# A change to a kernel

A Trainium2 kernel in raw Bass. Each change is traced through the code before it is run; then its result is given, and at the end why.

## The inputs

From the reference program:

~~~python
kernel_name = 'mk_adaln_d2_jaxref_r8_750dd2'
~~~

The reference program's inputs, by name, type and shape:

~~~text
L0_attn_x: float32 [16, 256, 128]
L0_attn_A: float32 [16]
L0_attn_W_b: float32 [16, 128]
L0_attn_b_b: float32 [16]
L0_attn_W_c: float32 [128, 16]
L0_attn_b_c: float32 [128]
L0_attn_D: float32 [128]
L0_attn_W_t: float32 [1, 128]
L0_attn_b_t: float32 [1]
L0_attn_W_o: float32 [128, 128]
L0_attn_b_o: float32 [128]
L0_ffn_gate_weight: float32 [8, 128]
L0_ffn_gate_up_proj: float32 [8, 256, 128]
L0_ffn_down_proj: float32 [8, 128, 128]
L0_ffn_similarity_matrix: float32 [8, 8]
L0_c: float32 [16, 128]
L0_wmod: float32 [128, 768]
L1_attn_w_q: float32 [128, 128]
L1_attn_w_k: float32 [128, 128]
L1_attn_w_v: float32 [128, 128]
L1_attn_w_o: float32 [128, 128]
L1_attn_rel_emb: float32 [65, 8]
L1_ffn_Wr1: float32 [128, 32]
L1_ffn_br1: float32 [32]
L1_ffn_Wr2: float32 [32, 8]
L1_ffn_br2: float32 [8]
L1_ffn_Ws1: float32 [128, 512]
L1_ffn_bs1: float32 [512]
L1_ffn_Ws2: float32 [512, 128]
L1_ffn_bs2: float32 [128]
L1_ffn_We1: float32 [8, 128, 512]
L1_ffn_be1: float32 [8, 512]
L1_ffn_We2: float32 [8, 512, 128]
L1_ffn_be2: float32 [8, 128]
L1_c: float32 [16, 128]
L1_wmod: float32 [128, 768]
~~~

## The kernel

This version passes the check below. Parts that the changes do not touch are left out, as marked.

~~~python
from contextlib import ExitStack
import concourse.bass as bass
from concourse import mybir
F32 = mybir.dt.float32
BF16 = mybir.dt.bfloat16
U32 = mybir.dt.uint32
ALU = mybir.AluOpType
ACT = mybir.ActivationFunctionType
AX = mybir.AxisListType.X
P = 128
B, S, D = 16, 256, 128
TOK = B * S
NT = TOK // P
CH = 512
NC = TOK // CH
TPC = CH // P
N = 16
H, HD = 16, 8
REL = 32
EPS = 1e-5
NEG = -1e18
E = 8
# ... lines 23 to 25 left out
THRESHOLD = 0.7
RANK_AT = 0
NP = B // 2
HS = 2 * H
X0 = 160
QB = X0 + P
RING = 3
VW = HD + 1
LOWEST = -3e38
W1W = I1 + I1 + KB1 + D
OB = I1 + I1 + KB1
GT = 256
UT = 4
NG = (2 * TOK + E * (GT - 1)) // GT
FULL = (NG - 1) // UT
LAST = NG - FULL * UT
RW = D + 1
KT = TOK // GT
def build(nc, A, out):
    ctx = ExitStack()
    with ctx:
        def sb(name, shape, dt=F32):
            return ctx.enter_context(nc.sbuf_tensor("sb_" + name, shape, dt))
        def sem(name):
            return ctx.enter_context(nc.semaphore(name))
        bank = [ctx.enter_context(nc.psum_tensor(f"bank{i}", [P, 512], F32)) for i in range(8)]
        def scratch(name, shape, dt=F32):
            return nc.dram_tensor(name, shape, dt).ap()
        X = sb("X", [P, NT, D])
        GATE = sb("GATE", [P, 2, B, D])
        ident = sb("ident", [P, P])
        identb = sb("identb", [P, P], BF16)
        ones = sb("ones", [P, P])
        cT = sb("cT", [P, 2, B])
        scT = sb("scT", [P, 2, B])
        MOD = sb("MOD", [P, 2, 6, B])
        GG = sb("GG", [B, 4, D])
        GT1 = sb("GT1", [B, 4, D])
        ST = sb("ST", [P, NT, 6])
        MV = sb("MV", [P, NT, 2])
        RSTD = sb("RSTD", [P, NT])
        SD = sb("SD", [P, NT])
        XN = sb("XN", [P, 2, TPC, D])
        epsc = sb("epsc", [P, 1])
        TMP = sb("TMP", [P, 2, CH])
        ARENA = 154 * 1024 // 4
        arena = sb("arena", [P, ARENA])
        class Region:
            def __init__(self, at=0):
                self.at = at
            def take(self, n, dt=F32):
                words = n if dt == F32 else (n + 1) // 2
                v = arena[:, self.at:self.at + words]
                self.at += words
                assert self.at <= ARENA, self.at * 4
                return v if dt == F32 else v.bitcast(BF16)
        R = Region()
        hT = R.take(TOK)
        ACC = R.take(NT * D).rearrange("p (t d) -> p t d", t=NT)
        dense_base = R.at
        R = Region(dense_base)
        wmod = R.take(2 * 6 * D).rearrange("p (l n) -> p l n", l=2)
# ... lines 88 to 97 left out
        ZM = R.take(8 * D).rearrange("p (b o) -> p b o", b=8)
        EZ = R.take(2 * S).rearrange("p (h t) -> p h t", h=2)
        SIG = R.take(2 * S).rearrange("p (h t) -> p h t", h=2)
        AE = R.take(2 * S).rearrange("p (h t) -> p h t", h=2)
        BU = R.take(2 * S).rearrange("p (h t) -> p h t", h=2)
        HSC = R.take(2 * S).rearrange("p (h t) -> p h t", h=2)
        scan_end = R.at
        R = Region(dense_base)
# ... lines 106 to 108 left out
        NE = NT * E
        def table(n=NE):
            return R.take(n)
# ... lines 112 to 116 left out
        MM = table(E * E).rearrange("p (i j) -> p i j", i=E)
        WD = R.take(NE).rearrange("p (e t) -> p e t", e=E)
# ... lines 119 to 121 left out
        SG = R.take(2 * CH).rearrange("p (s n) -> p s n", s=2)
# ... lines 123 to 125 left out
        R = Region(moe_base)
# ... lines 127 to 133 left out
        ME, IN, EX = [R.take(NE).rearrange("p (e t) -> p e t", e=E) for _ in range(3)]
# ... lines 135 to 139 left out
        ROWS = [R.take(NT * RW).rearrange("p (t n) -> p t n", t=NT) for _ in range(2)]
# ... lines 141 to 144 left out
        R = Region(moe_units)
        HMT = R.take(2 * KB1 * GT).rearrange("p (s k n) -> p s k n", s=2, k=KB1)
        XR = R.take(UT * 2 * RW).rearrange("p (s r n) -> p s r n", s=UT, r=2)
        rid = R.take(UT * 2).rearrange("p (s r) -> p s r", s=UT).bitcast(U32)
        XT = R.take(2 * GT).rearrange("p (s n) -> p s n", s=2)
        YS = R.take(UT * GT).rearrange("p (s r n) -> p s r n", s=UT, r=2)
        YG = [r.rearrange("p t n -> p (t n)")[:, 0:NT * D].rearrange("p (t n) -> p t n", t=NT) for r in ROWS]
        R = Region(dense_base)
# ... lines 153 to 158 left out
        QR = R.take(2 * CH).rearrange("p (s n) -> p s n", s=2)
        KR = R.take(2 * CH).rearrange("p (s n) -> p s n", s=2)
        HI = R.take(4 * CH, BF16).rearrange("p (s w n) -> p s w n", s=2, w=2)
        LO = R.take(4 * CH, BF16).rearrange("p (s w n) -> p s w n", s=2, w=2)
        VT = R.take(2 * TPC * H * VW).rearrange("p (s t n) -> p s t n", s=2, t=TPC)
        before_attention = max(R.at, scan_end, moe0_end)
        R = Region(0)
        BH = R.take(HS * QB, BF16).rearrange("p (h q) -> p h q", h=HS)
        BL = R.take(HS * QB, BF16).rearrange("p (h q) -> p h q", h=HS)
# ... lines 168 to 171 left out
        QG = R.take(HS * S, BF16).rearrange("p (h q) -> p h q", h=HS)
        KG = R.take(HS * S, BF16).rearrange("p (h q) -> p h q", h=HS)
        relk = R.take(X0 * HD).rearrange("p (x d) -> p x d", d=HD)
        GTf = R.take(X0 + P)
        GTB = R.take(X0 + P, BF16)
# ... lines 177 to 180 left out
        NM = R.take(2 * 32, BF16).rearrange("p (c n) -> p c n", c=2)
        VS = R.take(TPC * H * VW).rearrange("p (t h v) -> p t h v", t=TPC, h=H)
        CTS = R.take(2 * CH).rearrange("p (s n) -> p s n", s=2)
        RS = R.take(HS * 64).rearrange("p (h i) -> p h i", h=HS)
        half_mask = R.take(1)
        attn_end = R.at
        R = Region(0)
        C1 = R.take(TOK)
        R1 = R.take(TOK)
        R = Region(early)
        DN = R.take(CH)
        DR = R.take(CH)
        DN7, DR7 = R.take(CH), R.take(CH)
        CX = R.take(2 * CH).rearrange("p (s n) -> p s n", s=2)
# ... lines 195 to 199 left out
        vD = scratch("v_rows", [TOK, H * VW])
        cD = scratch("context", [H * VW, TOK])
        rD = scratch("context_rel", [P, TOK])
        xsD = scratch("dispatched_rows", [NG * GT, RW])
        yD = scratch("expert_results", [2 * TOK + NG * GT // 8, D])
        s_const = sem("s_const")
        s_x = [sem(f"s_xin{c}") for c in range(NC)]
        s_set = sem("s_set")
        s_cm = sem("s_cm")
        s_mod = sem("s_mod")
        s_gg = sem("s_gg")
        s_gst = sem("s_gst")
        s_gld = sem("s_gld")
# ... lines 213 to 263 left out
        s_mx = sem("s_mx")
        s_mc = sem("s_mc")
        s_tm = sem("s_tm")
        s_nm = sem("s_nm")
        s_mr = sem("s_mr")
        s_r2 = sem("s_r2")
        s_ex = sem("s_ex")
        s_pv = sem("s_pv")
        s_pe = sem("s_pe")
        s_rl = sem("s_rl")
        s_re = sem("s_re")
        s_cst = [sem("s_cst0"), sem("s_cst1")]
        s_rst = sem("s_rst")
        s_cin = [sem("s_cin0"), sem("s_cin1")]
# ... lines 278 to 308 left out
        def chunk(ap, c):
            return ap[:, c * CH:(c + 1) * CH]
        def wait(eng, s, v):
            if isinstance(v, int) and v <= 0:
                return
            eng.wait_ge(s, v)
        @block.sync
        def _(sp):
            n = [0]
            def const(dst, src):
                sp.dma_start(dst, src).then_inc(s_const, 16)
                n[0] += 1
            for c in range(NC):
                sp.dma_start(X[:, c * TPC:(c + 1) * TPC, :],
                             A["x"][c * CH:(c + 1) * CH, :].rearrange("(t p) d -> p t d", p=P)).then_inc(s_x[c], 16)
            const(cT[:, :, :], A["cT"])
            const(wmod[:, :, :], A["wmod"])
            const(ident[:, :], A["ident"])
            const(WBpad[:, 112:128], A["wbT"])
            const(WTpad[:, 112:128], A["wt16"])
            const(Wcr[:, :], A["wc8"])
            const(WoT[:, :], A["woT0"])
            const(small[:, 0:1], A["bb8"])
            const(small[:, 1:2], A["A8"])
            const(small[:, 2:3], A["bt"])
            const(small[:, 3:4], A["Dv"])
            const(bcol[:, :], A["bc"])
            const(borow[0:1, :], A["bo"])
            const(blockmask[:, :], A["blockmask"])
            assert n[0] == 14
            half = NG * GT // 8
            for x in range(8):
                sp.dma_start(xsD[x * half:(x + 1) * half, :], A["padding"]).then_inc(s_pad, 16)
            for dst, src in ((relk[:, :, :], A["relk"]), (GTf[0:25, :], A["gt"]), (rel0r[:, :], A["rel0r"]),
                             (rel0c[0:25, :], A["rel0c"]), (half_mask[0:25, :], A["lowrows"])):
                sp.dma_start(dst, src).then_inc(s_tab, 16)
# ... lines 345 to 355 left out
            def w0_load(e, k):
                sp.dma_start(W0[:, k, :], A["w0"][e]).then_inc(s_w[0][k], 16)
# ... lines 358 to 369 left out
            def load_pair(i, first):
                at = i * CH
                if not first:
                    sp.wait_ge(s_r2, i * 24)
                for dst, src in ((QG, qD), (KG, kD)):
                    sp.dma_start(dst[0:3 * HD, :, :].rearrange("p (h s) q -> p h (s q)", h=H),
                                 src[:, :, bass.ds(at, CH)].rearrange("h r t -> r h t")).then_inc(s_in, 16)
                sp.dma_start(QG[25:26, :, :], A["zerorow"]).then_inc(s_in, 16)
# ... lines 378 to 393 left out
            def load_values(i, first):
                if not first:
                    sp.wait_ge(s_pv, i * 4)
                sp.dma_start(VS[:, :, :, :].rearrange("p t h v -> p t (h v)"),
                             vD[bass.ds(i * CH, CH), :].rearrange("(t p) n -> p t n", p=P)).then_inc(s_vin, 16)
            def move_maxima(i):
                sp.wait_ge(s_nm, i + 1)
                for g in range(2):
                    sp.dma_start(QG[25:26, g * H:(g + 1) * H, :].rearrange("o h q -> o (h q)"),
                                 NM[:, g, :]).then_inc(s_mr, 16)
            def store_values(i):
                for w in range(4):
                    s, hb = w // 2, w % 2
                    sp.wait_ge(s_pe, i * 4 + w + 1)
                    at = i * CH + s * S
                    for j in range(4):
                        src = CTS[32 * j:32 * j + VW, w % 2, :].rearrange("v (g q) -> v g q", g=2)
                        sp.dma_start(
                            cD.rearrange("(g j v) t -> j v g t", g=4, j=4)[j, :, 2 * hb:2 * hb + 2, bass.ds(at, S)],
                            src).then_inc(s_cst[w % 2], 16)
            def store_relative(i):
                sp.wait_ge(s_re, i * 4 + 4)
                for s in range(2):
                    for j in range(4):
                        sp.dma_start(
                            rD.rearrange("(h d) t -> d h t", h=H)[:, :, bass.ds(i * CH + s * S + 64 * j, 64)],
                            RS[32 * j:32 * j + HD, :, :].rearrange("d (h s) i -> d h s i", s=2)[:, :, s, :]
                        ).then_inc(s_rst, 16)
            load_values(0, True)
            move_maxima(0)
            with sp.Fori(1, NP) as i:
                load_pair(i, False)
                store_values(i - 1)
                load_values(i, False)
                move_maxima(i)
                store_relative(i - 1)
            sp.wait_ge(s_r2, 24 * NP)
            for s, k in ((s_cst[0], 16 * 8), (s_cst[1], 16 * 8), (s_rst, 16 * 8)):
                sp.wait_ge(s, k * (NP - 1))
            part = (NP - 1) * CH
            values = cD.rearrange("(h v) t -> h v t", v=VW)
            sp.dma_start(DN[0:H * (NP - 1), :], values[:, HD, 0:part].rearrange("h (c t) -> c h t", c=NP - 1)
                         ).then_inc(s_din, 16)
# ... lines 437 to 442 left out
            for s, k in ((s_cst[0], 16 * 8), (s_cst[1], 16 * 8), (s_rst, 16 * 8)):
                sp.wait_ge(s, k * NP)
            sp.dma_start(DN7[0:H, :], values[:, HD, part:TOK]).then_inc(s_din, 16)
            sp.dma_start(chunk(C1, NP - 1), values[:, 0:HD, part:TOK]).then_inc(s_cin[1], 16)
            sp.dma_start(chunk(R1, NP - 1), chunk(rD, NP - 1)).then_inc(s_cin[1], 16)
            sp.wait_ge(s_yr, 2 * NC)
            for dst, src in ((Wr1[:, :], A["wr1"]), (Wr2[0:33, :], A["wr2"]), (br1[0:32, :], A["br1"]),
# ... lines 450 to 454 left out
            def load_tile(j, k):
                sp.dma_start(XR[:, k, :, :], xsD[bass.ds(j * GT, GT), :].rearrange("(r p) n -> p r n", p=P)
                             ).then_inc(s_xr[k], 16)
                e = sp.value_load(texpu[0:1, bass.ds(j, 1)], min_val=0, max_val=E - 1)
                sp.dma_start(W1[:, k, :], A["w1"][bass.ds(e, 1)].rearrange("o p n -> p (o n)")).then_inc(s_ew[k], 16)
# ... lines 460 to 464 left out
            def next_tiles(i, n):
                for k in range(n):
                    sp.wait_ge(s_ys, i * UT - UT + k + 1)
                    load_tile(i * UT + k, k)
# ... lines 469 to 484 left out
        def _(pool):
# ... lines 486 to 493 left out
            def residual(c, u):
                pool.wait_ge(s_gt, u + 1)
                xs = X[:, c * TPC:(c + 1) * TPC, :].rearrange("p t f -> p (t f)")
                nc.gpsimd.tensor_tensor(xs, xs, TMP[:, c % 2, :], ALU.add).then_inc(s_yr, 1)
# ... lines 498 to 510 left out
            for c in range(NC):
                k = c % 2
                pool.wait_ge(s_rot, 5 * c + 2)
                wait(pool, s_lo, 2 * (c - 1))
                nc.gpsimd.tensor_tensor(QR[:, k, :], RT_1[:, 0, :], RT_2[:, 0, :], ALU.add).then_inc(s_qr, 1)
                if c >= 2:
                    pool.wait_ge(s_qst[k], 16 * 7 * (c // 2))
                for w, src in ((0, QR), (1, KR)):
                    pool.wait_ge(s_hi, 2 * c + w + 1)
                    nc.gpsimd.tensor_tensor(LO[:, k, w, :], src[:, k, :], HI[:, k, w, :], ALU.subtract
                                            ).then_inc(s_lo, 1)
            for c in range(NC):
                if c == NC - 1:
                    for x in range(3):
                        residual(x, NC + x)
                pool.wait_ge(s_cin[c // (NP - 1)], 32)
                nc.gpsimd.tensor_tensor(chunk(C1, c), chunk(C1, c), chunk(R1, c), ALU.add).then_inc(s_cr, 1)
            for c in range(3, NC):
                residual(c, NC + c)
            pool.wait_ge(s_pad, 16 * 8)
            pool.wait_ge(s_rows, 2 * NC)
            pool.wait_ge(s_ids, 1)
            for k in range(2):
                pool.wait_ge(s_dest, k + 1)
# ... lines 535 to 538 left out
            def results_out(j, k):
                pool.wait_ge(s_ys, j + 1)
                pool.sem_inc(s_turn, 1)
                for r in range(2):
                    nc.gpsimd.indirect_dma_start(
                        yD[:, :], bass.IndirectOffsetOnAxis(ap=rid[:, k, r:r + 1], axis=0),
                        YS[:, k, r, :], None).then_inc(s_yo[k], 16)
# ... lines 546 to 552 left out
                pool.wait_ge(s_yl[c], 32)
                cs = slice(c * TPC, (c + 1) * TPC)
                nc.gpsimd.tensor_tensor(YG[1][:, cs, :], YG[1][:, cs, :],
                                        w2[:, cs].unsqueeze(2).to_broadcast([P, TPC, D]), ALU.mult).then_inc(s_y2, 1)
        @block.scalar
        def _(act):
            act.wait_ge(s_const, 16 * 14)
            nc.scalar.activation(scT[:, :, :], cT[:, :, :], ACT.Silu).then_inc(s_cm, 1)
            def layer_norm(n):
                l, first = n // 2, 3 * (n % 2)
                act.wait_ge(s_mv, (n + 1) * NC)
                nc.scalar.activation(SD[:, :], MV[:, :, 1], ACT.Sqrt, bias=epsc[:, :]).then_inc(s_sd, 1)
                for c in range(NC):
                    act.wait_ge(s_tr, n * NC + c + 1)
                    for s in range(2):
                        b = 2 * c + s
                        ins = nc.scalar.activation(hT[:, b * S:(b + 1) * S], bank[c % 2][:, s * S:(s + 1) * S],
                                                   ACT.Identity, scale=MOD[:, l, first + 1, b:b + 1],
                                                   bias=MOD[:, l, first, b:b + 1])
                    ins.then_inc(s_hT, 1)
            layer_norm(0)
            for h in range(2):
                act.wait_ge(s_ssm, h + 1)
                nc.scalar.activation(EZ[:, h, :], bank[2 + h][:, S:2 * S], ACT.Exp, scale=-1.0,
                                     bias=small[:, 4:5]).then_inc(s_ez, 1)
            for h in range(2):
                act.wait_ge(s_sig, h + 1)
                nc.scalar.activation(AE[:, h, :], SIG[:, h, :], ACT.Exp, scale=small[:, 5:6],
                                     bias=small[:, 6:7]).then_inc(s_ae, 1)
            layer_norm(1)
            act.wait_ge(s_lg, 1)
            nc.scalar.activation(PR[:, :, :], LG[:, :, :], ACT.Exp).then_inc(s_el, 1)
            def moe0(i, first):
                for j in range(2 * NC):
                    u = i * 2 * NC + j
                    act.wait_ge(s_up[0], u + 1)
                    wait(act, s_hm, u - 1)
                    nc.scalar.activation(SG[:, j % 2, :], bank[j % 2][:, :], ACT.Silu).then_inc(s_act[0], 1)
            moe0(0, True)
# ... lines 592 to 594 left out
            for c in range(NC):
                k = c % 2
                if c >= 2:
                    act.wait_ge(s_qst[k], 16 * 7 * (c // 2))
                for w, src in ((0, QR), (1, KR)):
                    act.wait_ge(s_rot, 5 * c + 5) if w else act.wait_ge(s_qr, c + 1)
                    nc.scalar.copy(HI[:, k, w, :], src[:, k, :]).then_inc(s_hi, 1)
            def bias_high(i, banks=range(18)):
                if not isinstance(i, int) and banks[0] == 0:
                    act.wait_ge(s_r2, i * 24)
                for g in banks:
                    act.wait_ge(s_gen, i * 18 + g + 1)
                    at = g * 16
                    nc.scalar.copy(BH[:, :, at:at + 16].rearrange("p h q -> p q h"),
                                   bank[g % RING][:, :].rearrange("p (q h) -> p q h", h=HS)).then_inc(s_bh, 1)
            def exponentials(i):
                for r in range(24):
                    act.wait_ge(s_r2, i * 24 + r + 1)
                    dst = PT0[:, 2 * r:2 * r + 2, :] if r < 16 else PT1[:, 4 * (r - 16):4 * (r - 16) + 4, :]
                    q = S if r < 16 else P
                    nc.scalar.activation(dst, bank[r % RING][:, :].rearrange("p (h q) -> p h q", q=q),
                                         ACT.Exp).then_inc(s_ex, 1)
            def values_out(i, units=range(4)):
                for w in units:
                    act.wait_ge(s_pv, i * 4 + w + 1)
                    v = 16 * 4 * (2 * i + w // 2)
                    wait(act, s_cst[w % 2], v)
                    nc.scalar.copy(CTS[:, w % 2, :], bank[3 + w % 2][:, :]).then_inc(s_pe, 1)
            bias_high(0)
            exponentials(0)
# ... lines 625 to 633 left out
            layer_norm(3)
            act.wait_ge(s_lg, 2)
            nc.scalar.activation(PR[:, :, :], LG[:, :, :], ACT.Exp).then_inc(s_el, 1)
            for c in range(NC):
                act.wait_ge(s_back, c + 1)
                for k in range(2):
                    nc.scalar.copy(ROWS[k][:, c * TPC:(c + 1) * TPC, 0:D],
                                   bank[6 + c % 2][:, :].rearrange("p (t d) -> p t d", t=TPC)).then_inc(s_rows, 1)
            for c in range(NC):
                wait(act, s_sdn, c - 1)
                for b in range(KB1):
                    act.wait_ge(s_sup, c * KB1 + b + 1)
                    nc.scalar.activation(HM1[:, c % 2, b, :], bank[b][:, :], ACT.Silu,
                                         bias=W1S[:, 2 * I1 + b:2 * I1 + b + 1]).then_inc(s_sact, 1)
            act.wait_ge(s_lg, 3)
            nc.scalar.activation(w2[:, :], m2[:, :], ACT.Exp).then_inc(s_el, 1)
            def hidden(j, k):
                wait(act, s_dn[1], j - 1)
                for b in range(KB1):
                    act.wait_ge(s_up[1], 2 * j + b // 2 + 1)
                    nc.scalar.activation(HMT[:, k % 2, b, :], bank[2 * (k % 2) + b // 2][:, b % 2 * GT:(b % 2 + 1) * GT],
                                         ACT.Silu, bias=W1[:, k, 2 * I1 + b:2 * I1 + b + 1]).then_inc(s_act[1], 1)
# ... lines 656 to 660 left out
            for k in range(LAST):
                hidden(FULL * UT + k, k)
            act.wait_ge(s_lg, 4)
            for c in range(NC):
                act.wait_ge(s_yl[c], 32)
                for t in range(TPC):
                    T = c * TPC + t
# ... lines 668 to 670 left out
        def _(dve):
            chain = [0]
            def link(ins):
                chain[0] += 1
                ins.then_inc(s_dv, 1)
                dve.wait_ge(s_dv, chain[0])
            v = nc.vector
            def statistics(c):
                for t in range(TPC):
                    ins = v.bn_stats(ST[:, c * TPC + t, :], X[:, c * TPC + t, :])
                link(ins)
                for t in range(TPC):
                    ins = v.bn_aggr(MV[:, c * TPC + t, :], ST[:, c * TPC + t, :])
                ins.then_inc(s_mv, 1)
            v.memset(epsc[:, :], EPS)
            for i in range(8):
                link(v.memset(bank[i][:, :], 0.0))
            for c in range(NC):
                dve.wait_ge(s_x[c], 16)
                statistics(c)
            dve.wait_ge(s_const, 16 * 14)
            v.tensor_copy(identb[:, :], ident[:, :])
            v.tensor_scalar(small[:, 4:5], small[:, 2:3], -1.0, None, ALU.mult)
            v.tensor_scalar(small[:, 5:6], small[:, 1:2], 0.99, None, ALU.mult)
            v.tensor_scalar(small[:, 6:7], small[:, 1:2], 0.01, None, ALU.mult)
            link(v.tensor_scalar(M2[:, :], WoT[:, :], small[:, 3:4], None, ALU.mult))
            dve.wait_ge(s_mod, 1)
# ... lines 698 to 714 left out
            def normalise(n):
                dve.wait_ge(s_sd, n + 1)
                link(v.reciprocal(RSTD[:, :], SD[:, :]))
                for c in range(NC):
                    wait(dve, s_tr, n * NC + c - 1)
                    for t in range(TPC):
                        T = c * TPC + t
                        ins = v.tensor_scalar(XN[:, c % 2, t, :], X[:, T, :], MV[:, T, 0:1], RSTD[:, T:T + 1],
                                              ALU.subtract, ALU.mult)
                    ins.then_inc(s_xn, 1)
            def gated(c, src, g, u0):
                wait(dve, s_yr, u0 + c - 1 if c >= 2 else 0)
                t4 = TMP[:, c % 2, :].rearrange("p (b t f) -> p b t f", b=2, t=2)
                for b in range(2):
                    gate = GATE[:, g, 2 * c + b, :].unsqueeze(1).to_broadcast([P, 2, D])
                    ins = v.tensor_tensor(t4[:, b], src[:, b], gate, ALU.mult)
                ins.then_inc(s_gt, 1)
            def add_gated(c, src, g, done):
                t4 = TMP[:, c % 2, :].rearrange("p (b t f) -> p b t f", b=2, t=2)
                for b in range(2):
                    gate = GATE[:, g, 2 * c + b, :].unsqueeze(1).to_broadcast([P, 2, D])
                    ins = v.tensor_tensor(t4[:, b], src[:, b], gate, ALU.mult)
                link(ins)
                xs = X[:, c * TPC:(c + 1) * TPC, :].rearrange("p t f -> p (t f)")
                ins = v.tensor_tensor(xs, xs, TMP[:, c % 2, :], ALU.add)
                ins.then_inc(done, 1)
# ... lines 741 to 768 left out
            def bc_e(a):
                return a.unsqueeze(2).to_broadcast([P, NT, E])
            iota3 = iota[:, :].unsqueeze(1).to_broadcast([P, NT, E])
            def pick(values, best, onehot):
                link(v.tensor_reduce(best, values, AX, ALU.max))
                link(v.tensor_tensor(EQ[:, :, :], values, bc_e(best), ALU.is_lt))
                link(v.tensor_scalar(EQ[:, :, :], EQ[:, :, :], float(E), None, ALU.mult))
                link(v.tensor_tensor(EQ[:, :, :], EQ[:, :, :], iota3, ALU.add))
                link(v.tensor_reduce(idx[:, :], EQ[:, :, :], AX, ALU.min))
                return v.tensor_tensor(onehot, iota3, bc_e(idx[:, :]), ALU.is_equal)
            def softmax_shift(m):
                lg = bank[2 if m else 6][:, 0:NE].rearrange("p (t e) -> p t e", t=NT)
                link(v.tensor_reduce(m1[:, :], lg, AX, ALU.max))
                v.tensor_tensor(LG[:, :, :], lg, bc_e(m1[:, :]), ALU.subtract).then_inc(s_lg, 1)
            def softmax_end():
                link(v.tensor_reduce(ssum[:, :], PR[:, :, :], AX, ALU.add))
                link(v.reciprocal(ssum[:, :], ssum[:, :]))
                link(v.tensor_tensor(PR[:, :, :], PR[:, :, :], bc_e(ssum[:, :]), ALU.mult))
            def second(m):
                link(v.tensor_tensor(CD[:, :, :], PR[:, :, :], OH1[:, :, :], ALU.subtract))
                link(v.scalar_tensor_tensor(out=CD[:, :, :], in0=OH1[:, :, :], scalar=-4.0, in1=CD[:, :, :],
                                            op0=ALU.mult, op1=ALU.add))
                link(pick(CD[:, :, :], m, OH2[:, :, :]))
# ... lines 792 to 832 left out
            def accumulate(m, u, j, src):
                c = j % NC
                dve.wait_ge(s_dn[m], u + 1)
                wait(dve, s_acc[m], u - NC + 1 + (NC if m else 0))
                for t in range(TPC):
                    T = c * TPC + t
                    ins = v.scalar_tensor_tensor(out=ACC[:, T, :], in0=src[:, t * D:(t + 1) * D],
                                                 scalar=wstep[:, (j // NC) % 2, T:T + 1], in1=ACC[:, T, :],
                                                 op0=ALU.mult, op1=ALU.add)
                ins.then_inc(s_acc[m], 1)
            def step_weights(m, i, table, e0, n):
                wait(dve, s_acc[m], e0)
                ins = v.tensor_copy(wstep[:, 0:n, :], table)
                ins.then_inc(s_ws[m], 1)
# ... lines 847 to 862 left out
            def statistics0(c):
                dve.wait_ge(s_r0, c + 1)
                statistics(c)
# ... lines 866 to 910 left out
            def bias_low(i):
                for g in range(18):
                    dve.wait_ge(s_bh, i * 18 + g + 1)
                    at = g * 16
                    v.tensor_tensor(BL[:, :, at:at + 16].rearrange("p h q -> p q h"),
                                    bank[g % RING][:, :].rearrange("p (q h) -> p q h", h=HS),
                                    BH[:, :, at:at + 16].rearrange("p h q -> p q h"), ALU.subtract).then_inc(s_bl, 1)
            def maxima(i, relative=False):
                for r in range(24):
                    dve.wait_ge(s_r1, i * 24 + r + 1)
                    dst = MX0[:, 2 * r:2 * r + 2, :] if r < 16 else MX1[:, 4 * (r - 16):4 * (r - 16) + 4, :]
                    v.tensor_reduce(dst.rearrange("p h b -> p (h b)"),
                                    bank[r % RING][:, :].rearrange("p (b c) -> p b c", c=32), AX, ALU.max,
                                    apply_transpose=True).then_inc(s_mx, 1)
                    if relative and r in (9, 17):
                        relative_out(i - 1, (r // 8 - 1,))
                dve.wait_ge(s_mx, (i + 1) * 24)
                v.tensor_tensor(MX0[:, :, 4:8], MX0[:, :, 4:8], MX1[:, :, :], ALU.max).then_inc(s_mc, 1)
            def row_maxima(i):
                dve.wait_ge(s_tm, i + 1)
                wait(dve, s_mr, i * 32)
                v.tensor_reduce(NM[:, :, :], bank[7][:, 0:2 * P].rearrange("p (h g c) -> p h c g", h=2, g=4),
                                AX, ALU.max, negate=True).then_inc(s_nm, 1)
            def relative_out(i, units=range(4)):
                for w in units:
                    dve.wait_ge(s_rl, i * 4 + w + 1)
                    if w == 0:
                        wait(dve, s_rst, i * 16 * 8)
                    v.tensor_copy(RS[:, :, 16 * w:16 * w + 16].rearrange("p h i -> p i h"),
                                  bank[5 + w % 2][:, :].rearrange("p (i h) -> p i h", h=HS)).then_inc(s_re, 1)
            bias_low(0)
            maxima(0)
            row_maxima(0)
            with dve.Fori(1, NP) as i:
                bias_low(i)
                maxima(i, relative=True)
                row_maxima(i)
                relative_out(i - 1, (2, 3))
            dve.wait_ge(s_din, 16)
            v.reciprocal(DR[0:H * (NP - 1), :], DN[0:H * (NP - 1), :]).then_inc(s_dr, 1)
            relative_out(NP - 1)
            dve.wait_ge(s_gld, 32)
            for c in range(NC + 1):
                if c == NC // 2:
                    dve.wait_ge(s_din, 32)
                    v.reciprocal(DR7[0:H, :], DN7[0:H, :]).then_inc(s_dr, 1)
                if c < NC:
                    dve.wait_ge(s_cr, c + 1)
                    dve.wait_ge(s_db, c + 1)
                    wait(dve, s_y, NC + c - 1)
                    v.tensor_tensor(CX[:, c % 2, :], chunk(C1, c), bank[c % 2][:, :], ALU.mult).then_inc(s_cx, 1)
                if c:
# ... lines 963 to 972 left out
            for c in range(NC):
                dve.wait_ge(s_cnt, 3 + c)
                wait(dve, s_m1, 1 + c - 1)
                v.tensor_scalar(RT1[0:32, c % 2, :], bank[3 + c % 2][0:32, :], br1[0:32, :], 0.0, ALU.add, ALU.max
                                ).then_inc(s_oh, 1)
# ... lines 978 to 1028 left out
            def tile_in(j, k):
                dve.wait_ge(s_xp, j + 1)
                if not isinstance(j, int) or j >= UT:
                    dve.wait_ge(s_yo[k], 32 * (j // UT) if isinstance(j, int) else step[0] * 32 + (32 if k < step[1] else 0))
                v.tensor_copy(rid[:, k, :].unsqueeze(2), XR[:, k, :, D:RW])
                wait(dve, s_up[1], 2 * (j - 1))
                v.tensor_copy(XT[:, k % 2, :], bank[4 + k % 2][:, 0:GT]).then_inc(s_xt, 1)
            def results(j, k):
                dve.wait_ge(s_dn[1], j + 1)
                v.tensor_tensor(YS[:, k, :, :], bank[6 + k % 2][:, 0:GT].rearrange("p (r n) -> p r n", r=2),
                                W1[:, k, OB:OB + D].unsqueeze(1).to_broadcast([P, 2, D]), ALU.add).then_inc(s_ys, 1)
# ... lines 1040 to 1064 left out
        def _(pe):
# ... lines 1066 to 1072 left out
                    mm(bank[0][:, at:at + B], wmod[:, l, m * D:(m + 1) * D], scT[:, l, :], start=True, stop=True)
            for l in range(2):
                for g, m in ((0, 2), (1, 5)):
                    at = (2 * l + g) * D
                    ins = mm(bank[1][0:B, at:at + D], scT[:, l, :], wmod[:, l, m * D:(m + 1) * D], start=True, stop=True)
            ins.then_inc(s_mod, 1)
            mm(bank[4][:, 0:D], Wcr[:, :], WoT[:, :], start=True, stop=True)
            mm(bank[5][0:1, 0:D], bcol[:, :], WoT[:, :], start=True, stop=True).then_inc(s_m1, 1)
            def layer_norm(n):
                for c in range(NC):
                    pe.wait_ge(s_xn, n * NC + c + 1)
                    wait(pe, s_hT, n * NC + c - 1)
                    if n == 0 and c == 0:
                        pe.wait_ge(s_gg, 1)
                    for t in range(TPC):
                        ins = nc.tensor.transpose(bank[c % 2][:, t * P:(t + 1) * P], XN[:, c % 2, t, :], ident[:, :])
                    ins.then_inc(s_tr, 1)
# ... lines 1090 to 1099 left out
            for c in range(NC):
                pe.wait_ge(s_hs, c // 4 + 1)
                wait(pe, s_gt, c - 1)
                for t in range(TPC):
                    T = c * TPC + t
# ... lines 1105 to 1119 left out
            def down0(u, j):
                k = (j // NC) % 2
                pe.wait_ge(s_hm, u + 1)
                wait(pe, s_acc[0], u - 1)
                for t in range(TPC):
                    ins = mm(bank[4 + j % 2][:, t * D:(t + 1) * D], HM0[:, j % 2, t * P:(t + 1) * P],
                             W0[:, k, 2 * F0:3 * F0], start=True, stop=True)
                ins.then_inc(s_dn[0], 1)
# ... lines 1128 to 1145 left out
            for c in range(NC):
                pe.wait_ge(s_hT, 3 * NC)
                for w in range(4):
                    if c:
                        pe.wait_ge(s_rot, 5 * (c - 1) + w + 1)
                    mm(bank[w][:, :], Wqkv[:, w, :], chunk(hT, c), start=True, stop=True).then_inc(s_pj, 1)
                wait(pe, s_v, c)
                for t in range(TPC):
                    T = c * TPC + t
# ... lines 1155 to 1157 left out
            def relative_scores(i, banks):
                for g in banks:
                    if g < RING:
                        if not isinstance(i, int):
                            pe.wait_ge(s_ex, (i - 1) * 24 + 21 + g + 1)
                    else:
                        pe.wait_ge(s_bl, i * 18 + g - RING + 1)
                    for x in range(16):
                        q = g * 16 + x
                        local = q if q < X0 else q - X0
                        col = q if q < X0 else q - X0 + P
                        ins = mm(bank[g % RING][:, x * HS:(x + 1) * HS], GTB[:, X0 - local:X0 - local + P],
                                 QG[:, :, col], start=True, stop=True)
                    ins.then_inc(s_gen, 1)
            def scores(i, rnd, banks=range(24)):
                done = s_r1 if rnd == 1 else s_r2
                for r in banks:
                    if r < RING:
                        if rnd == 1:
                            pe.wait_ge(s_bl, i * 18 + 15 + r + 1)
                        else:
                            pe.wait_ge(s_mx, i * 24 + 21 + r + 1)
                    else:
                        pe.wait_ge(s_mx if rnd == 1 else s_ex, i * 24 + r - RING + 1)
                    if r == 0 and rnd == 1:
                        pe.wait_ge(s_bl, i * 18 + 18)
                    dst = bank[r % RING]
                    if r < 16:
                        d3 = dst[:, :].rearrange("p (h q) -> p h q", q=S)
                        for x in range(2):
                            h = 2 * r + x
                            mm(d3[:, x, :], KG[:, h, 0:P], QG[:, h, :], start=(x == 0), stop=False,
                               skip_group_check=True)
                        ins = mm(d3[:, :, 0:X0], identb[:, :], BH[:, 2 * r:2 * r + 2, 0:X0], start=False,
                                 stop=(rnd == 1), skip_group_check=True)
                        if rnd == 2:
                            ins = mm(d3[:, :, 0:X0], identb[:, :], BL[:, 2 * r:2 * r + 2, 0:X0], start=False,
                                     stop=True, skip_group_check=True)
                    else:
                        h0 = 4 * (r - 16)
                        for x in range(4):
                            mm(dst[:, x * P:(x + 1) * P], KG[:, h0 + x, P:S], QG[:, h0 + x, P:S], start=(x == 0),
                               stop=False, skip_group_check=True)
                        ins = mm(dst[:, :].rearrange("p (h q) -> p h q", q=P), identb[:, :], BH[:, h0:h0 + 4, X0:QB],
                                 start=False, stop=(rnd == 1), skip_group_check=True)
                        if rnd == 2:
                            ins = mm(dst[:, :].rearrange("p (h q) -> p h q", q=P), identb[:, :],
                                     BL[:, h0:h0 + 4, X0:QB], start=False, stop=True, skip_group_check=True)
                    ins.then_inc(done, 1)
            def transpose_maxima(i):
                pe.wait_ge(s_mc, i + 1)
                wait(pe, s_nm, i)
                for g in range(2):
                    ins = nc.tensor.transpose(bank[7][:, g * P:(g + 1) * P],
                                              MX0[:, g * H:(g + 1) * H, :].rearrange("p h b -> p (h b)"), ident[:, :])
                ins.then_inc(s_tm, 1)
            def weighted_values(i, halves=range(8)):
                if halves[0] == 0:
                    pe.wait_ge(s_vin, (i + 1) * 16)
                    pe.wait_ge(s_ex, (i + 1) * 24)
                for half in halves:
                    w, g = half // 2, half % 2
                    s, hb = w // 2, w % 2
                    if g == 0:
                        pe.wait_ge(s_pe, i * 4 + w - 1 if w >= 2 else i * 4)
                    if True:
                        for j in range(4):
# ... lines 1225 to 1234 left out
            def weighted_relative(i, parts=range(8)):
                for part in parts:
                    w = part // 2
                    if part % 2 == 0:
                        pe.wait_ge(s_re, i * 4 + w - 1 if w >= 2 else i * 4)
                    for x in range(8 * (part % 2), 8 * (part % 2) + 8):
                        a = 16 * w + x
# ... lines 1242 to 1305 left out
            for c in range(NC + 1):
# ... lines 1307 to 1310 left out
                if c:
                    pe.wait_ge(s_oh, 1 + c)
                    for t in range(TPC):
                        T = (c - 1) * TPC + t
# ... lines 1315 to 1317 left out
            for c in range(NC):
                if c >= 2:
                    pe.wait_ge(s_rows, 2 * (c - 1))
                for t in range(TPC):
                    T = c * TPC + t
# ... lines 1323 to 1325 left out
            def ranks():
                pe.wait_ge(s_tot, 1)
                pe.wait_ge(s_rows, 2 * NC)
                mm(bank[6][:, 0:E], below[:, :], tot[:, :], start=True, stop=True, skip_group_check=True)
                mm(bank[6][:, E:2 * E], ones[:, :], tot[:, :], start=True, stop=True, skip_group_check=True
                   ).then_inc(s_rank, 1)
# ... lines 1332 to 1352 left out
            def transpose_tile(j, k, arrived):
                pe.wait_ge(s_xr[k], arrived)
                wait(pe, s_xt, j - 1)
                for r in range(2):
                    ins = nc.tensor.transpose(bank[4 + k % 2][:, r * P:(r + 1) * P], XR[:, k, r, 0:D], ident[:, :])
                ins.then_inc(s_xp, 1)
            def up_tile(j, k, arrived):
                pe.wait_ge(s_xt, j + 1)
                pe.wait_ge(s_ew[k], arrived)
                for b in range(KB1):
                    if b % 2 == 0:
                        wait(pe, s_act[1], (j - 2) * KB1 + b + 2)
                    ins = mm(bank[2 * (k % 2) + b // 2][:, b % 2 * GT:(b % 2 + 1) * GT], W1[:, k, b * P:(b + 1) * P],
                             XT[:, k % 2, :], start=True, stop=True, skip_group_check=True)
                    if b % 2:
                        ins.then_inc(s_up[1], 1)
            def down_tile(j, k):
                pe.wait_ge(s_act[1], (j + 1) * KB1)
                wait(pe, s_ys, j - 1)
                for r in range(2):
                    for b in range(KB1):
                        ins = mm(bank[6 + k % 2][:, r * D:(r + 1) * D], HMT[:, k % 2, b, r * P:(r + 1) * P],
                                 W1[:, k, I1 + b * D:I1 + (b + 1) * D], start=(b == 0), stop=(b == KB1 - 1),
                                 skip_group_check=True)
                ins.then_inc(s_dn[1], 1)
# ... lines 1378 to 1396 left out
_SHAPE = (16, 256, 128)
def constants():
# ... lines 1399 to 1405 left out
    k["steps"] = np.tile(np.stack([count, count * np.float32(GT)])[None], (P, 1, 1))
# ... lines 1407 to 1409 left out
    k["iota"] = np.tile(np.arange(E, dtype=np.float32), (P, 1))
# ... lines 1411 to 1416 left out
    low = np.zeros((25, 1), np.float32)
# ... lines 1418 to 1424 left out
    cos, sin = np.tile(cos, (H, 1)), np.tile(sin, (H, 1))
# ... lines 1426 to 1428 left out
def kernel(**inputs):
# ... lines 1430 to 1434 left out
    L = {}
# ... lines 1436 to 1440 left out
    L["wc8"] = np.tile(a["L0_attn_W_c"], (1, 8))
    L["woT0"] = a["L0_attn_W_o"].T
    L["bb8"] = np.tile(a["L0_attn_b_b"], 8)[:, None]
    L["A8"] = np.tile(a["L0_attn_A"], 8)[:, None]
    L["bt"] = np.tile(a["L0_attn_b_t"], P)[:, None]
# ... lines 1446 to 1449 left out
    L["sim"] = np.tile(a["L0_ffn_similarity_matrix"][None], (P, 1, 1))
# ... lines 1451 to 1457 left out
    L["rel0"] = np.tile(rel[0], H)[:, None]
    L["rel0r"] = np.tile(rel[0][None], (P, 1))
# ... lines 1460 to 1477 left out
    for name, v in L.items():
# ... lines 1479 to 1485 left out
        args[name] = nc.dram_tensor(f"in_{name}", v.shape, dt, kind="ExternalInput").ap()
    out = nc.dram_tensor("out_dram", (TOK, D), F32, kind="ExternalOutput").ap()
# ... lines 1488 to 1491 left out
~~~

## The check

Each version is built for the chip and then run in the instruction-level simulator with its race detector on. The run must end, and the outputs must be finite and agree with the reference within bounds. A version can fail by a data race, a semaphore race, a deadlock, NaN or inf, wrong values, a read of memory that it has not written, or a refusal by the build. The simulator fills memory that was never written with NaN and refuses most reads of bytes that still belong to an earlier tile. The race detector takes semaphore waits and drains, with what follows from them, as order. Queue order serves between TensorE's matmuls and transposes, except in the row-tile case below; on another engine it does not order a compute instruction's write after an earlier compute instruction's read, whatever the distance. It also counts as data races, when nothing orders them, two engines on one PSUM bank and 32-partition quadrant, reads included; two matmuls from different row tiles of one tiling mode into one bank and quadrant; and two Pool instructions in which different Q7 cores both read or both write the same 16 partitions, the cores being counted from each operand's start partition. A wait on an engine's compute instruction covers its earlier compute instructions. Most reads of SBUF or PSUM bytes last written under another tensor's name are refused, padding included.

## Change 1, to the kernel above

~~~diff
--- before.py
+++ after.py
@@ -30,6 +30,7 @@
 X0 = 160
 QB = X0 + P
 RING = 3
+RING2 = 5
 VW = HD + 1
 LOWEST = -3e38
 W1W = I1 + I1 + KB1 + D
@@ -203,6 +204,7 @@
         xsD = scratch("dispatched_rows", [NG * GT, RW])
         yD = scratch("expert_results", [2 * TOK + NG * GT // 8, D])
         s_const = sem("s_const")
+        s_cw = sem("s_cw")
         s_x = [sem(f"s_xin{c}") for c in range(NC)]
         s_set = sem("s_set")
         s_cm = sem("s_cm")
@@ -267,6 +269,7 @@
         s_nm = sem("s_nm")
         s_mr = sem("s_mr")
         s_r2 = sem("s_r2")
+        s_ba = sem("s_ba")
         s_ex = sem("s_ex")
         s_pv = sem("s_pv")
         s_pe = sem("s_pe")
@@ -318,11 +321,11 @@
             def const(dst, src):
                 sp.dma_start(dst, src).then_inc(s_const, 16)
                 n[0] += 1
+            sp.dma_start(cT[:, :, :], A["cT"]).then_inc(s_cw, 16)
+            sp.dma_start(wmod[:, :, :], A["wmod"]).then_inc(s_cw, 16)
             for c in range(NC):
                 sp.dma_start(X[:, c * TPC:(c + 1) * TPC, :],
                              A["x"][c * CH:(c + 1) * CH, :].rearrange("(t p) d -> p t d", p=P)).then_inc(s_x[c], 16)
-            const(cT[:, :, :], A["cT"])
-            const(wmod[:, :, :], A["wmod"])
             const(ident[:, :], A["ident"])
             const(WBpad[:, 112:128], A["wbT"])
             const(WTpad[:, 112:128], A["wt16"])
@@ -335,7 +338,7 @@
             const(bcol[:, :], A["bc"])
             const(borow[0:1, :], A["bo"])
             const(blockmask[:, :], A["blockmask"])
-            assert n[0] == 14
+            assert n[0] == 12
             half = NG * GT // 8
             for x in range(8):
                 sp.dma_start(xsD[x * half:(x + 1) * half, :], A["padding"]).then_inc(s_pad, 16)
@@ -521,11 +524,11 @@
                                             ).then_inc(s_lo, 1)
             for c in range(NC):
                 if c == NC - 1:
-                    for x in range(3):
+                    for x in range(5):
                         residual(x, NC + x)
                 pool.wait_ge(s_cin[c // (NP - 1)], 32)
                 nc.gpsimd.tensor_tensor(chunk(C1, c), chunk(C1, c), chunk(R1, c), ALU.add).then_inc(s_cr, 1)
-            for c in range(3, NC):
+            for c in range(5, NC):
                 residual(c, NC + c)
             pool.wait_ge(s_pad, 16 * 8)
             pool.wait_ge(s_rows, 2 * NC)
@@ -556,7 +559,7 @@
                                         w2[:, cs].unsqueeze(2).to_broadcast([P, TPC, D]), ALU.mult).then_inc(s_y2, 1)
         @block.scalar
         def _(act):
-            act.wait_ge(s_const, 16 * 14)
+            act.wait_ge(s_cw, 32)
             nc.scalar.activation(scT[:, :, :], cT[:, :, :], ACT.Silu).then_inc(s_cm, 1)
             def layer_norm(n):
                 l, first = n // 2, 3 * (n % 2)
@@ -609,10 +612,10 @@
                                    bank[g % RING][:, :].rearrange("p (q h) -> p q h", h=HS)).then_inc(s_bh, 1)
             def exponentials(i):
                 for r in range(24):
-                    act.wait_ge(s_r2, i * 24 + r + 1)
+                    act.wait_ge(s_ba, i * 24 + r + 1)
                     dst = PT0[:, 2 * r:2 * r + 2, :] if r < 16 else PT1[:, 4 * (r - 16):4 * (r - 16) + 4, :]
                     q = S if r < 16 else P
-                    nc.scalar.activation(dst, bank[r % RING][:, :].rearrange("p (h q) -> p h q", q=q),
+                    nc.scalar.activation(dst, bank[r % RING2][:, :].rearrange("p (h q) -> p h q", q=q),
                                          ACT.Exp).then_inc(s_ex, 1)
             def values_out(i, units=range(4)):
                 for w in units:
@@ -688,7 +691,7 @@
             for c in range(NC):
                 dve.wait_ge(s_x[c], 16)
                 statistics(c)
-            dve.wait_ge(s_const, 16 * 14)
+            dve.wait_ge(s_const, 16 * 12)
             v.tensor_copy(identb[:, :], ident[:, :])
             v.tensor_scalar(small[:, 4:5], small[:, 2:3], -1.0, None, ALU.mult)
             v.tensor_scalar(small[:, 5:6], small[:, 1:2], 0.99, None, ALU.mult)
@@ -938,14 +941,26 @@
                         wait(dve, s_rst, i * 16 * 8)
                     v.tensor_copy(RS[:, :, 16 * w:16 * w + 16].rearrange("p h i -> p i h"),
                                   bank[5 + w % 2][:, :].rearrange("p (i h) -> p i h", h=HS)).then_inc(s_re, 1)
+            def add_low(i):
+                for r in range(24):
+                    dve.wait_ge(s_r2, i * 24 + r + 1)
+                    if r < 16:
+                        dst = bank[r % RING2][:, :].rearrange("p (h q) -> p h q", q=S)[:, :, 0:X0]
+                        low = BL[:, 2 * r:2 * r + 2, 0:X0]
+                    else:
+                        dst = bank[r % RING2][:, :].rearrange("p (h q) -> p h q", q=P)
+                        low = BL[:, 4 * (r - 16):4 * (r - 16) + 4, X0:QB]
+                    v.tensor_tensor(dst, dst, low, ALU.add).then_inc(s_ba, 1)
             bias_low(0)
             maxima(0)
             row_maxima(0)
+            add_low(0)
             with dve.Fori(1, NP) as i:
                 bias_low(i)
                 maxima(i, relative=True)
                 row_maxima(i)
                 relative_out(i - 1, (2, 3))
+                add_low(i)
             dve.wait_ge(s_din, 16)
             v.reciprocal(DR[0:H * (NP - 1), :], DN[0:H * (NP - 1), :]).then_inc(s_dr, 1)
             relative_out(NP - 1)
@@ -1076,6 +1091,7 @@
                     at = (2 * l + g) * D
                     ins = mm(bank[1][0:B, at:at + D], scT[:, l, :], wmod[:, l, m * D:(m + 1) * D], start=True, stop=True)
             ins.then_inc(s_mod, 1)
+            pe.wait_ge(s_const, 16 * 12)
             mm(bank[4][:, 0:D], Wcr[:, :], WoT[:, :], start=True, stop=True)
             mm(bank[5][0:1, 0:D], bcol[:, :], WoT[:, :], start=True, stop=True).then_inc(s_m1, 1)
             def layer_norm(n):
@@ -1171,17 +1187,20 @@
                     ins.then_inc(s_gen, 1)
             def scores(i, rnd, banks=range(24)):
                 done = s_r1 if rnd == 1 else s_r2
+                ring = RING if rnd == 1 else RING2
                 for r in banks:
                     if r < RING:
                         if rnd == 1:
                             pe.wait_ge(s_bl, i * 18 + 15 + r + 1)
                         else:
                             pe.wait_ge(s_mx, i * 24 + 21 + r + 1)
+                    elif r < ring:
+                        wait(pe, s_pe, 4 * i)
                     else:
-                        pe.wait_ge(s_mx if rnd == 1 else s_ex, i * 24 + r - RING + 1)
+                        pe.wait_ge(s_mx if rnd == 1 else s_ex, i * 24 + r - ring + 1)
                     if r == 0 and rnd == 1:
                         pe.wait_ge(s_bl, i * 18 + 18)
-                    dst = bank[r % RING]
+                    dst = bank[r % ring]
                     if r < 16:
                         d3 = dst[:, :].rearrange("p (h q) -> p h q", q=S)
                         for x in range(2):
@@ -1189,20 +1208,14 @@
                             mm(d3[:, x, :], KG[:, h, 0:P], QG[:, h, :], start=(x == 0), stop=False,
                                skip_group_check=True)
                         ins = mm(d3[:, :, 0:X0], identb[:, :], BH[:, 2 * r:2 * r + 2, 0:X0], start=False,
-                                 stop=(rnd == 1), skip_group_check=True)
-                        if rnd == 2:
-                            ins = mm(d3[:, :, 0:X0], identb[:, :], BL[:, 2 * r:2 * r + 2, 0:X0], start=False,
-                                     stop=True, skip_group_check=True)
+                                 stop=True, skip_group_check=True)
                     else:
                         h0 = 4 * (r - 16)
                         for x in range(4):
                             mm(dst[:, x * P:(x + 1) * P], KG[:, h0 + x, P:S], QG[:, h0 + x, P:S], start=(x == 0),
                                stop=False, skip_group_check=True)
                         ins = mm(dst[:, :].rearrange("p (h q) -> p h q", q=P), identb[:, :], BH[:, h0:h0 + 4, X0:QB],
-                                 start=False, stop=(rnd == 1), skip_group_check=True)
-                        if rnd == 2:
-                            ins = mm(dst[:, :].rearrange("p (h q) -> p h q", q=P), identb[:, :],
-                                     BL[:, h0:h0 + 4, X0:QB], start=False, stop=True, skip_group_check=True)
+                                 start=False, stop=True, skip_group_check=True)
                     ins.then_inc(done, 1)
             def transpose_maxima(i):
                 pe.wait_ge(s_mc, i + 1)
~~~

### Trace

1. Hunks in order.
- New constant `RING2 = 5`, and new semaphores `s_cw` and `s_ba`.
- SP: the `cT` and `wmod` loads move ahead of X, onto `s_cw`. The assert goes from 14 to 12.
- Pool: residuals 0..4, not 0..2, are done before the last `C1` add.
- ACT: the first wait is `s_cw` 32. `exponentials` waits `s_ba` and reads `bank[r % 5]`.
- DVE: the const wait is 16*12. `add_low` adds BL in place in banks 0..4, at the end of each trip.
- PE: a const wait is added before the `Wcr` matmul. Round 2 uses banks 0..4, r=3,4 wait `s_pe`, and the BL matmuls go.

2. Constants. `s_cw` receives exactly 32, and both loads are waited for in full. Printed `s_const` loads: ident, WBpad, WTpad, Wcr, WoT, four small columns, bcol, borow, blockmask = 12, so 192 is the full count. ACT's `scT` needs only cT. ACT's later reads of `small[:, 4:5]` and `MOD` follow DVE work waited for through `s_mv`, `s_tr` and `s_ssm`. PE reads Wcr, WoT and bcol after the new wait. PE's opening lines are partly left out, including its wait before the wmod matmuls.

3. Is the new DVE operand set legal? For r<16, dst is PSUM fp32 [P,2,160] and low is BL bf16 [P,2,160]. For r>=16 both are [P,4,128]. One input is in PSUM, the other in SBUF, and the output is a 4-byte dtype. The Trainium skill's PSUM page allows one PSUM tensor input and 4-byte writes, so the form is legal.

4. Accumulation in round 2. For r=0, x=0 starts with `start=True` and clears the bank's bits. x=1 lands on clear bits and overwrites. The BH matmul then adds, with stop=True. DVE adds BL after `s_r2`. The next matmul in that bank starts with a clear, so the DVE write leaves nothing behind. The sum is again QK + BH + BL.

5. Bank reuse within round 2, i=0. r=0,1,2 wait `s_mx` 22,23,24, the round 1 readers of banks 0,1,2. r=5 (bank 0) waits `s_ex` 1, whose exponential waited `s_ba` 1, so both add_low(0) and its reader are done. Middle, i=3, r=12 (bank 2): `s_ex` 72+8=80, exponential r=7 on bank 2. Last, r=23 (bank 3): `s_ex` i*24+19, exponential r=18 on bank 3. All match.

6. Banks 3 and 4 against the value outputs. r=3,4 of trip i wait `s_pe` 4*i, all four copies of trip i-1. At i=0 the wait vanishes, but `s_mx` and earlier `s_bl` waits cover previous DVE reads, and `s_bl` rests on `s_bh`, which covers ACT. `weighted_values(i)` waits `s_ex` (i+1)*24 before writing banks 3,4, covering every exponential. Can `s_pe` 4*i come? SP runs `store_values(i-1)`, which needs it, before `move_maxima(i)`, so round 2, which needs the moved maxima, already depended on it.

7. Return to banks 0..2 at the next trip. `relative_scores(i)` g=0,1,2 waits `s_ex` (i-1)*24+22,23,24. Final users under ring 5: bank 0 by r=20, bank 1 by r=21, bank 2 by r=22. Counts 21,22,23 are needed, so 22,23,24 suffice.

8. Could DVE and PE lock? DVE runs `relative_out(i-1, (2, 3))` before `add_low(i)`, while PE at r=5 needs `s_ba`. If weighted_relative(i-1) were issued after r=5, this would be a cycle. The PE loop is left out. However, in the earlier version `exponentials(i)` itself waits only on the scores semaphore before it overwrites PT0 and PT1, and the relative outputs span all HS heads per column. The earlier version's freedom from races thus points to weighted_relative(i-1) preceding scores(i, 2). No cycle appears.

9. BL between trips. bias_low(i) g=0 writes columns 0:16 of BL, read by add_low(i-1) for r<16. The chain `s_bh`, `s_gen`, `s_ex` (i-1)*24+22, `s_ba` covers r up to 21. Columns from 160 are written at g=10, after `s_ex` i*24. Ordered.

10. BL and BH at the end. Removing the BL matmuls moved BL's last reader from PE to DVE, so `s_r2` no longer says that BL is free. Who relies on it? `bias_high(i)` and `load_pair(i)` touch BH, QG and KG, still read by PE. SP's tail has `sp.wait_ge(s_r2, 24 * NP)` before reloading the arena. Then come `s_cst` and `s_rst` waits at `k * (NP - 1)`, which concern trip 6 only.

11. Addresses. BH starts at word 0 with 32*288/2 = 4608 words, so BL is words 4608..9216. C1 and R1 restart at `Region(0)`: C1 is 0..4096, R1 4096..8192. The DMA of R1's first seven chunks (part = 3584) covers 4096..7680, inside BL.

12. What is ordered at `s_r2` = 192? PE's r=23 of trip 7 waited `s_ex` 168+19, hence add_low r=0..18. r=19..23 are unordered. r=19 reads heads 12..15, columns 160:288, words 6416..6912. r=20 reads heads 16..19, words 6992..7488. Both lie in R1's range, on all 128 partitions. DVE's r=23 itself can start only after the same `s_r2` value that releases SP.

13. Which DMA writes there? Pool waits `s_cin[0]` 32 for c=0..6, so two loads, of C1 and R1, feed it. They are among the left-out SP lines between the DN load and the `k * NP` waits. If they stood after `store_values(NP - 1)`, its `s_pe` wait would reach `s_ex` 192 and cover add_low. The split into `s_cin[0]` and `s_cin[1]`, with the `k * (NP - 1)` waits and the printed `s_r2` wait ahead of DN, points to an early load of the seven finished chunks. The last-chunk loads after `k * NP` are covered.

14. Pool residuals. residual(4) needs gated(4), done on DVE about loop trip 5, which needs `s_cr` 6. Pool has given 7. DVE's trip 4 waits `s_din` 32, which SP supplies without Pool's residuals. No cycle.

15. Weighing. Bank rotation, `s_pe` guard and inter-trip BL reuse hold. The weak place is the tail, where SP's reload of R1 is released by `s_r2` while add_low(7) r=19..21 still read BL bytes under it. The placement of that load is unseen, but its guard only makes sense ahead of the final stores. Forecast: a data race between the R1 load and DVE's BL reads.

Verdict before the run: it fails with a data race (chance of passing: 22 in 100).

### Result

The version failed with a data race.

~~~text
RaceCondition: Single-core race (core 0)
WRITE(sb_arena) without proper synchronization with prior op READ(sb_arena) which is DVE instruction #1387, but this WRITE is only synchronized with DVE instructions through #1386. The current op is SDMA packets on HWDGE queue of SP (qSPDynamicHW) engines 0,1,2,3,4,5,6,7,8,9,10,11,12,13,14,15 (#331 on engine 0).
Prior Instruction I-3682 : DVE TensorTensor wait:S[s_r2]>=R[DVE_tmp_3604] out=[dt.float32@bank4_set:[[512, 128], [1, 512]]] in=[dt.float32@bank4_set:[[512, 128], [1, 512]], dt.bfloat16@sb_arena_set+12832:[[78848, 128], [288, 4], [1, 128]]] op=AluOpType.add  update:S[s_ba]++1
Current Instruction I-394 :  SP DMACopy out=[dt.float32@sb_arena_set+4096:[[39424, 128], [1, 3584]]] in=[dt.float32@context_rel_set:[[4096, 128], [1, 3584]]] queue=qSPDynamicHW mode=Copy oob_is_err=True cce_op=AluOpType.bypass single_packet=False ant_dge_precooked=True  update:S[s_cin0]+=16
~~~

## Trying a fix

Steps 11 to 13 found it. Source offset 12832 is word 6416, `add_low(7)` at r=19 on `bank4`; I-394 writes words 4096 to 7680. `s_r2` leaves that read, #1387, uncovered. SP must wait for all 192 `s_ba` counts, which follow `s_r2` 192 too.

~~~diff
--- before.py
+++ after.py
@@ -431,5 +431,5 @@
                 move_maxima(i)
                 store_relative(i - 1)
-            sp.wait_ge(s_r2, 24 * NP)
+            sp.wait_ge(s_ba, 24 * NP)
             for s, k in ((s_cst[0], 16 * 8), (s_cst[1], 16 * 8), (s_rst, 16 * 8)):
                 sp.wait_ge(s, k * (NP - 1))
~~~

The last `s_ba` increment ends DVE's final BL read, and DVE had waited `s_r2` 192, so the PE reads stay covered. DVE there needs PE and `s_ex`, with `move_maxima(7)` and `store_relative(6)` already issued by SP, so no cycle appears. Earlier trips ran before the reported write. The remaining risk is a second fault after it, in left-out tail lines or the moved residuals. Chance of passing: 87 in 100.

The patched version passed the check.

The run confirms that the patched version, not run on a chip, is free of the R1 race and of any cycle or later fault that the check finds. The patch cures the fault: DVE's final read precedes the reload. It gives up the overlap of SP's early tail loads with the last adds. The try's "all 192" is more than the R1 load needs: r=22 and r=23 read past word 7680, so an `s_ba` count of 190 beside the old `s_r2` wait would order that load. Where the DN load's region starts is not printed. No part of the change is lost.

## Why change 1 failed

The rule is the checker's: a write after another engine's read needs an order, from semaphore waits or drains and what follows from them, that covers the read. Before the change PE's own BL matmuls preceded each `s_r2` increment, so a count of 192 also meant that the low half had been read; DVE's `add_low` reads it only afterwards. The Trainium skill's architecture page calls engines independent and unsynced access to the same memory a real hazard. On a chip a late add could therefore take reloaded words as bias; how often is not known.

The trace in hindsight. Steps 10 to 13 decided it.

Two slips, harmless to the verdict. Step 10 says that the `k * (NP - 1)` waits "concern trip 6 only"; 128*7 = 896 counts the stores of trips 0 to 6. Step 11 says that words 4096..7680 lie "inside BL"; BL starts at 4608, so words 4096..4608 belong to BH and only 4608..7680 overlap BL.

Step 13 inferred the early `R1` load from left-out lines; the message settles it. Step 8's order of the relative outputs and step 6's need for the moved maxima also rested on unprinted PE lines. The patched version passes with both unchanged, so the check found no cycle or race there. The same holds for the opening PE wait that step 2 could not see.

To carry over. When a change moves the last read of a buffer from one engine to another, find every wait that used the old engine's semaphore as leave to overwrite those bytes, including waits after the loop where another region reuses the addresses.
